# A change to a kernel

A Trainium2 kernel in raw Bass. Each change is traced through the code before it is run; then its result is given, and at the end why.

## The inputs

The reference program's inputs, by name, type and shape:

~~~text
x: float32 [8, 256, 256]
ctx_1024: float32 [8, 120, 256]
L0_xattn_Wq: float32 [256, 512]
L0_xattn_Wkv: float32 [256, 1024]
L0_xattn_null_kv: float32 [2, 64]
L0_xattn_ln_q_g: float32 [512]
L0_xattn_ln_q_b: float32 [512]
L0_xattn_ln_out_g: float32 [512]
L0_xattn_ln_out_b: float32 [512]
L0_xattn_Wout: float32 [512, 256]
L0_ffn_norm_weight: float32 [256]
L0_ffn_router_w: float32 [8, 256]
L0_ffn_router_b: float32 [8]
L0_ffn_fc1_w: float32 [8, 1024, 256]
L0_ffn_fc1_b: float32 [8, 1024]
L0_ffn_fc2_w: float32 [8, 256, 1024]
L0_ffn_fc2_b: float32 [8, 256]
~~~

## The kernel

This version passes the check below. Parts that the changes do not touch are left out, as marked.

~~~python
from contextlib import ExitStack
import concourse.bass as bass
from concourse import mybir
ALU = mybir.AluOpType
ACT = mybir.ActivationFunctionType
AX = mybir.AxisListType
F32 = mybir.dt.float32
F32R = mybir.dt.float32r
BF16 = mybir.dt.bfloat16
I32 = mybir.dt.int32
U32 = mybir.dt.uint32
P = 128
EPS = 1e-5
TOP_BIT = 30
FAR = 999.0
def steps(eng, n, stages, extra={}):
    lag = max(l for l, _ in stages)
    head = lag + 2
    pairs = (n - max(0, *(-l for l, _ in stages)) - head) // 2
    assert all(i < head or i >= head + 2 * max(pairs, 0) for i in extra)
    def step(i):
        for l, stage in stages:
            if 0 <= i - l < n:
                stage(i - l, (i - l) % 2, (i - l) // 2)
        if i in extra:
            extra[i]()
    for i in range(head):
        step(i)
    if pairs > 1:
        with eng.Fori(0, pairs) as j:
            for h in range(2):
                for l, stage in stages:
                    first = head + h - l
                    stage(2 * j + first, first % 2, j + first // 2)
    else:
        pairs = 0
    for i in range(head + 2 * pairs, n + lag):
        step(i)
def at_least(eng, sem, value):
    if isinstance(value, int) and value <= 0:
        return
    eng.wait_ge(sem, value)
def wait_apart(eng, sem, value, passes):
    at_least(eng, sem, value)
    if not isinstance(value, int):
        eng.sem_inc(passes)
def xattn_experts(nc, a, out, xn_dram):
    NB, NX, H = 8, 256, 256
    M = a["ctxT"].shape[-1]
    M1 = M + 1
    INNER = a["wq"].shape[-1]
    HEADS, HD = 8, INNER // 8
    C = INNER // P
    KH = H // P
    T = NB * NX
    NT = T // P
    E = a["w1T"].shape[0]
    FF = a["w1T"].shape[-1]
    FC = FF // P
    CAP = T // E
    CS = CAP // P
    ET = E * NT
    AHEAD = 3
    assert ET == P and CS == 2
    ctx = ExitStack()
    with ctx:
        def sb(name, shape, dt=F32):
            return ctx.enter_context(nc.sbuf_tensor(name, shape, dt))
        attention = ExitStack()
        def sba(name, shape, dt=F32):
            return attention.enter_context(nc.sbuf_tensor(name, shape, dt))
        def pb(name):
            return ctx.enter_context(nc.psum_tensor(name, [P, 512], F32))
        def sem(name):
            return ctx.enter_context(nc.semaphore(name))
        def sem2(name):
            return [sem(name + "_even"), sem(name + "_odd")]
# ... lines 78 to 135 left out
        w1 = sb("w1", [P, KH, FF])
        w2 = sb("w2", [P, FC, H])
        w1_hi = sb("w1_hi", [P, 2, KH, FF], F32R)
        w1_lo = sb("w1_lo", [P, 2, KH, FF], F32R)
        w2_hi = sb("w2_hi", [P, 2, FC, H], F32R)
        w2_lo = sb("w2_lo", [P, 2, FC, H], F32R)
        wk = sba("wk", [P, KH, INNER])
        wv = sba("wv", [P, KH, INNER])
        wq = sba("wq", [P, KH, INNER])
        wo = sba("wo", [P, C, H])
        bow = sba("bow", [P, C, P])
        gq = sba("gq", [P, INNER])
        bq = sba("bq", [P, INNER])
        wqsum = sba("wqsum", [P, KH])
        wqmean = sba("wqmean", [P, KH])
        cT = sba("cT", [P, 2 + AHEAD, KH, M])
        nkmax0 = sba("nkmax0", [P, 2, C])
        nkmax = sba("nkmax", [P, 2, C])
        nulld = sba("nulld", [P, 2, C])
        kexp = sba("kexp", [P, 2, C, M1])
        ksum = sba("ksum", [P, 2, C])
        krec = sba("krec", [P, 2, C])
        keT = sba("keT", [M1, INNER])
        vs = sba("vs", [M1, 2, INNER])
        kv = sba("kv", [P, NB, C, P])
        xT = sba("xT", [P, 2, KH, P])
        xs = sba("xs", [P, 2, H])
        xr = sba("xr", [P, 2, H])
        statx = sba("statx", [P, 2, 6])
        squares = sba("squares", [P, 2, INNER], BF16)
        sumsq = sba("sumsq", [P, 2, 1])
        stato = sba("stato", [P, 2, 6])
        mvx = sba("mvx", [P, 2, 2])
# ... lines 169 to 192 left out
        bank = [pb(f"bank{i}") for i in range(8)]
        s_wk = sem("s_wk")
        s_wv = sem("s_wv")
# ... lines 196 to 199 left out
        s_mean = sem("s_mean")
        s_wqsum = sem("s_wqsum")
        s_wqc = sem("s_wqc")
        s_const = sem("s_const")
        s_ctx = sem2("s_ctx")
        s_ctx_first = [sem(f"s_ctx_first{b}") for b in range(AHEAD)]
        s_k = sem("s_k")
        s_v = sem("s_v")
        s_kneg = sem("s_kneg")
        s_kexp = sem("s_kexp")
        s_vs = sem("s_vs")
        s_keT = sem("s_keT")
        s_keTs = sem("s_keTs")
        s_ctxkv = sem("s_ctxkv")
        s_ksum = sem("s_ksum")
        s_kv = sem("s_kv")
        s_x = sem2("s_x")
        s_xr = sem2("s_xr")
        s_eps = sem("s_eps")
        s_sq = sem("s_sq")
        s_var = sem("s_var")
        s_q = sem("s_q")
        s_rq = sem("s_rq")
        s_u = sem("s_u")
# ... lines 224 to 272 left out
        s_hml = sem("s_hml")
        s_y = sem("s_y")
        s_yb = sem("s_yb")
        s_ys = sem("s_ys")
        s_sc = sem2("s_sc")
        s_pass_dve, s_pass_pool, s_pass_sp = sem("s_pass_dve"), sem("s_pass_pool"), sem("s_pass_sp")
        def ctx_of(b, p):
            return cT[:, 2 + b if isinstance(b, int) and b < AHEAD else p]
        G = FC // 2
        def quarter(w, p, j):
            w = w[:] if p is None else w[:, p]
            rows, cols = w.shape[1], w.shape[2]
            if rows == KH:
                return w[:, j // 2, (j % 2) * (cols // 2):(j % 2 + 1) * (cols // 2)]
            return w[:, 2 * j:2 * j + 2, :]
        def bcast(ap, n):
            return ap.rearrange("(a n) -> a n", a=1).to_broadcast([P, n])
        PREP_BIAS = 1 + C
        PREP_MEAN = PREP_BIAS + KH + 1
        PREP_GAIN = PREP_MEAN + C
        PREP_DONE = PREP_GAIN + 1 + KH + C
        CONSTS = 9
        SM_PROB = 5
        ROUNDS = TOP_BIT // 2
        masks = bank[4][:, :].bitcast(BF16)
        SEL_RANKS, SEL_DONE = 2, 14
        def bit_counted(k):
            return 2 + 6 * k + 3
        BIT_MASKS = bit_counted(ROUNDS - 1) + 5
# ... lines 302 to 308 left out
        def _(sp):
            def ctx_load(b):
                if b >= AHEAD + 2:
                    sp.wait_ge(s_v, b - 1)
                into = ctx_of(b, b % 2)
                sp.dma_start(into, a["ctxT"][b]).then_inc(s_ctx_first[b] if b < AHEAD else s_ctx[b % 2], 16)
            def w_load(e, p, r):
                wait_apart(sp, s_w1l, 4 * e, s_pass_sp)
                sp.dma_start(w1[:], a["w1T"][e]).then_inc(s_w1, 16)
                wait_apart(sp, s_w2l, 4 * e, s_pass_sp)
                sp.dma_start(w2[:], a["w2T"][e]).then_inc(s_w2, 16)
            def x_load(t, p, r):
                wait_apart(sp, s_eps, 3 * (t - 1), s_pass_sp)
                wait_apart(sp, s_q, t - 1, s_pass_sp)
                sp.dma_start(xT[:, p], a["xT"][r][:, :, p * P:(p + 1) * P]).then_inc(s_x[p], 16)
                sp.dma_start(xs[:, p], a["x"][r][p * P:(p + 1) * P, :]).then_inc(s_x[p], 16)
            ctx_load(0)
            sp.dma_start(wk[:], a["wk"]).then_inc(s_wk, 16)
            sp.dma_start(nullk[:], a["nullk"]).then_inc(s_wk, 16)
            sp.dma_start(ident, a["ident"]).then_inc(s_ident, 16)
            sp.dma_start(wv[:], a["wv"]).then_inc(s_wv, 16)
            for p in range(2):
                sp.dma_start(vs[M:M1, p, :], a["nullv"]).then_inc(s_wv, 16)
            ctx_load(1)
            ctx_load(2)
            for dst, src in middle:
                sp.dma_start(dst, src).then_inc(s_mid, 16)
            for b in range(3, AHEAD + 2):
                ctx_load(b)
            for t in range(2):
                x_load(t, t, 0)
            for dst, src in late:
                sp.dma_start(dst, src).then_inc(s_late, 16)
            for b in range(AHEAD + 2, NB):
                ctx_load(b)
            w_load(0, 0, 0)
            def xr_load(t, p, r):
                wait_apart(sp, s_x1, t - 1, s_pass_sp)
                sp.dma_start(xr[:, p], a["x"][r][p * P:(p + 1) * P, :]).then_inc(s_xr[p], 16)
            def x1_store(t, p, r):
                wait_apart(sp, s_x1, t + 1, s_pass_sp)
                sp.dma_start(out[r][p * P:(p + 1) * P, :], x1[:, p]).then_inc(s_x1st[p], 16)
            def xn_store(t, p, r):
                wait_apart(sp, s_xn, t + 1, s_pass_sp)
                sp.dma_start(xn_dram[r][p * P:(p + 1) * P, :], xn[:, p]).then_inc(s_xnst[p], 16)
            steps(sp, NT, [(0, lambda t, p, r: None if isinstance(t, int) and t < 2 else x_load(t, p, r)),
                           (5, xr_load), (7, x1_store), (8, xn_store)])
            steps(sp, E - 1, [(0, lambda e, p, r: w_load(e + 1, 1 - p, r + p))])
        @block.tensor
        def _(pe):
            K, V, TK, CKV = bank[0], bank[1], bank[2], bank[3]
            mean_q, mean_o, bias_o = bank[4], bank[5], bank[6]
            def k_and_v(b, p, r):
                if isinstance(b, int) and b == 0:
                    pe.wait_ge(s_wk, 32)
                if isinstance(b, int) and b < AHEAD:
                    pe.wait_ge(s_ctx_first[b], 16)
                else:
                    pe.wait_ge(s_ctx[p], 16 * (r - 1 + p))
                at_least(pe, s_kexp, b)
                for c in range(C):
                    for k in range(KH):
                        mm = pe.matmul(K[:, c * M:(c + 1) * M], wk[:, k, c * P:(c + 1) * P], ctx_of(b, p)[:, k, :],
                                       start=(k == 0), stop=(k == KH - 1))
                mm.then_inc(s_k, 1)
                if isinstance(b, int) and b == 0:
                    pe.wait_ge(s_wv, 48)
                at_least(pe, s_vs, b)
                for k in range(KH):
                    mm = pe.matmul(V[0:M, :], ctx_of(b, p)[:, k, :], wv[:, k, :], start=(k == 0),
                                   stop=(k == KH - 1))
                mm.then_inc(s_v, 1)
            def k_turn(b, p, r):
                if isinstance(b, int) and b == 0:
                    pe.wait_ge(s_ident, 16)
                pe.wait_ge(s_kexp, b + 1)
                at_least(pe, s_keTs, b)
                for c in range(C):
                    mm = pe.transpose(TK[0:M1, c * P:(c + 1) * P], kexp[:, p, c, :], ident)
                mm.then_inc(s_keT, 1)
            def k_times_v(b, p, r):
                pe.wait_ge(s_keTs, b + 1)
                pe.wait_ge(s_vs, b + 1)
                at_least(pe, s_kv, b)
                for c in range(C):
                    mm = pe.matmul(CKV[:, c * P:(c + 1) * P], keT[:, c * P:(c + 1) * P],
                                   vs[:, p, c * P:(c + 1) * P], start=True, stop=True)
                mm.then_inc(s_ctxkv, 1)
            def query_mean():
                pe.wait_ge(s_mid, 16 * len(middle))
                for k in range(KH):
                    mm = pe.matmul(mean_q[:, 0:INNER], ones, wq[:, k, :], start=(k == 0), stop=(k == KH - 1))
                mm.then_inc(s_mean, 1)
            def bias_row():
                pe.wait_ge(s_prep, PREP_BIAS)
                for c in range(C):
                    mm = pe.matmul(bias_o[:, 0:H], bow[:, c, :], wo[:, c, :], start=(c == 0), stop=(c == C - 1))
                mm.then_inc(s_mean, 1)
            def output_mean():
                pe.wait_ge(s_prep, PREP_GAIN)
                for c in range(C):
                    mm = pe.matmul(mean_o[:, 0:H], ones, wo[:, c, :], start=(c == 0), stop=(c == C - 1))
                mm.then_inc(s_mean, 1)
            steps(pe, NB, [(1, k_turn), (0, k_and_v), (1, k_times_v)],
                  {1: query_mean, 2: bias_row, NB: output_mean})
            Q, O = bank[0:2], bank[2:4]
            TQ, TO, W, X = bank[4:8]
            def queries(t, p, r):
                pe.wait_ge(s_x[p], 32 * (r + 1))
                at_least(pe, s_u, t - 1)
                for k in range(KH):
                    mm = pe.matmul(Q[p][:, :], xT[:, p, k, :], wq[:, k, :], start=(k == 0), stop=(k == KH - 1))
                mm.then_inc(s_q, 1)
            def q_turn(t, p, r):
                pe.wait_ge(s_qe, t + 1)
                at_least(pe, s_qTs, t)
                for c in range(C):
                    mm = pe.transpose(TQ[:, c * P:(c + 1) * P], zq[:, p, c * P:(c + 1) * P], ident)
                mm.then_inc(s_qT, 1)
            def attend(t, p, r):
                pe.wait_ge(s_qTs, t + 1)
                if isinstance(t, int) and t < 2:
                    pe.wait_ge(s_kv, NB)
                at_least(pe, s_os, t - 1)
                for c in range(C):
                    mm = pe.matmul(O[p][:, c * P:(c + 1) * P], qT[:, c * P:(c + 1) * P], kv[:, r, c, :],
                                   start=True, stop=True)
                mm.then_inc(s_o, 1)
            def o_turn(t, p, r):
                pe.wait_ge(s_os, t + 1)
                at_least(pe, s_oTs, t)
                for c in range(C):
                    mm = pe.transpose(TO[:, c * P:(c + 1) * P], os_[:, p, c * P:(c + 1) * P], ident)
                mm.then_inc(s_oT, 1)
            def project(t, p, r):
                if isinstance(t, int) and t == 0:
                    pe.wait_ge(s_prep, PREP_DONE)
                pe.wait_ge(s_oTs, t + 1)
                at_least(pe, s_x1, t)
                for c in range(C):
                    mm = pe.matmul(W[:, 0:H], oT[:, c * P:(c + 1) * P], wo[:, c, :],
                                   start=(c == 0), stop=(c == C - 1))
                mm.then_inc(s_w, 1)
            def xn_turn(t, p, r):
                pe.wait_ge(s_xn, t + 1)
                at_least(pe, s_logit, t)
                for k in range(KH):
                    mm = pe.transpose(X[:, k * P:(k + 1) * P], xn[:, p, k * P:(k + 1) * P], ident)
                mm.then_inc(s_xnT, 1)
            def route(t, p, r):
                pe.wait_ge(s_xnTs, t + 1)
                for k in range(KH):
                    mm = pe.matmul(X[:, H:H + E], xnT[:, k * P:(k + 1) * P], rw[:, k, :],
                                   start=(k == 0), stop=(k == KH - 1))
                mm.then_inc(s_lg, 1)
            pe.wait_ge(s_kexp, NB)
            pe.wait_ge(s_vs, NB)
            pe.wait_ge(s_wqc, KH)
            steps(pe, NT, [(4, o_turn), (0, queries), (7, xn_turn), (3, attend), (2, q_turn), (7, route),
                           (4, project)])
            SEL = bank[0]
# ... lines 470 to 484 left out
            LIST, XE = bank[0], bank[1]
            HB, Y = bank[2:6], bank[6:8]
            def lists(e, p, r):
                pe.wait_ge(s_oh, (NT + 1) * (e + 1))
                at_least(pe, s_idx, 4 * e)
                for s in range(CS):
                    for t in range(NT):
                        mm = pe.matmul(LIST[:, 5 * s:5 * s + 5], onehot[:, t, s * P:(s + 1) * P],
                                       fields[:, t, :],
                                       start=(t == 0), stop=(t == NT - 1))
                mm.then_inc(s_il, 1)
            def xe_turn(e, p, r):
                pe.wait_ge(s_xe[p], 32 * (r + 1))
                at_least(pe, s_xes, KH * e)
                for s in range(CS):
                    for k in range(KH):
                        mm = pe.transpose(XE[:, k * CAP + s * P:k * CAP + (s + 1) * P],
                                          xe[:, p, s, k * P:(k + 1) * P], ident)
                mm.then_inc(s_xeT, 1)
# ... lines 504 to 533 left out
            stages += [(1, lambda e, p, r, g=g: second(g, e, p)) for g in range(G // 2)]
            stages += [(0, xe_turn)]
            stages += [(1, lambda e, p, r, g=g: second(g, e, p)) for g in range(G // 2, G)]
            steps(pe, E, stages)
        @block.vector
        def _(dve):
            K, CKV = bank[0], bank[3]
            mean_q, mean_o, bias_o = bank[4], bank[5], bank[6]
            dve.wait_ge(s_wk, 32)
            dve.tensor_scalar(nnullk[:], nullk[:], -1.0, None, ALU.mult).then_inc(s_prep, 1)
            dve.wait_ge(s_prep, 1)
            def bias_operands():
                dve.wait_ge(s_mid, 16 * len(middle))
                for c in range(C):
                    dve.tensor_scalar(bow[:, c, :], ones, bo[:, c:c + 1], float(NX), ALU.mult, ALU.mult)\
                       .then_inc(s_prep, 1)
            def centre_queries():
                dve.wait_ge(s_mean, 1)
                for k in range(KH):
                    dve.tensor_tensor(wq[:, k, :], wq[:, k, :], mean_q[:, 0:INNER], ALU.subtract)\
                       .then_inc(s_prep, 1)
            def gain_output():
                dve.wait_ge(s_wqsum, 1 + KH)
                dve.tensor_scalar(wqmean[:], wqsum[:], -1.0 / INNER, None, ALU.mult).then_inc(s_prep, 1)
                dve.wait_ge(s_mean, 2)
                for c in range(C):
                    dve.tensor_scalar(wo[:, c, :], wo[:, c, :], go[:, c:c + 1], None, ALU.mult)\
                       .then_inc(s_prep, 1)
            def centre_output():
                dve.tensor_copy(bout[:], bias_o[:, 0:H]).then_inc(s_prep, 1)
                for k in range(KH):
                    dve.tensor_scalar(rw[:, k, :], rw[:, k, :], nw[:, k:k + 1], None, ALU.mult)\
                       .then_inc(s_prep, 1)
                dve.wait_ge(s_mean, 3)
                for c in range(C):
                    dve.scalar_tensor_tensor(out=wo[:, c, :], in0=mean_o[:, 0:H], scalar=-float(NX) / INNER,
                                             in1=wo[:, c, :], op0=ALU.mult, op1=ALU.add).then_inc(s_prep, 1)
            def k_max(b, p, r):
                dve.wait_ge(s_k, b + 1)
                at_least(dve, s_kexp, b - 1)
                dve.tensor_reduce(nkmax0[:, p, :], K[:, 0:C * M].rearrange("q (c m) -> q c m", c=C), AX.X,
                                  ALU.max, negate=True).then_inc(s_kneg, 1)
                dve.wait_ge(s_kneg, 3 * b + 1)
                dve.tensor_tensor(nkmax[:, p, :], nkmax0[:, p, :], nnullk[:], ALU.min).then_inc(s_kneg, 1)
                dve.wait_ge(s_kneg, 3 * b + 2)
                dve.tensor_tensor(nulld[:, p, :], nkmax[:, p, :], nullk[:], ALU.add).then_inc(s_kneg, 1)
            def kv_scale(b, p, r):
                if isinstance(b, int) and b == 0:
                    dve.wait_ge(s_const, CONSTS)
                dve.wait_ge(s_kexp, b + 1)
                dve.tensor_tensor(ksum[:, p, :], ksum[:, p, :], kexp[:, p, :, M], ALU.add).then_inc(s_ksum, 1)
                dve.wait_ge(s_ksum, 2 * b + 1)
                dve.reciprocal(krec[:, p, :], ksum[:, p, :]).then_inc(s_ksum, 1)
# ... lines 587 to 590 left out
                    ins = dve.scalar_tensor_tensor(
                        out=kv[part, b, :, part],
                        in0=CKV[part, :].rearrange("q (c d) -> q c d", c=C)[:, :, part], scalar=8.0,
                        in1=krec[part, p, :].unsqueeze(2).to_broadcast([HD, C, HD]),
                        op0=ALU.mult, op1=ALU.mult)
                ins.then_inc(s_kv, 1)
            steps(dve, NB, [(0, k_max), (1, kv_scale)],
                  {1: bias_operands, 2: centre_queries, NB - 1: gain_output, NB: centre_output})
            Q, O = bank[0:2], bank[2:4]
            W, X = bank[6:8]
            heads = "q (h d) -> q h d"
            def x_stats(t, p, r):
                dve.wait_ge(s_x[p], 32 * (r + 1))
                dve.bn_stats(statx[:, p, :], xs[:, p, :]).then_inc(s_eps, 1)
            def x_aggr(t, p, r):
                wait_apart(dve, s_eps, 3 * t + 1, s_pass_dve)
                dve.bn_aggr(mvx[:, p, :], statx[:, p, :]).then_inc(s_eps, 1)
            def x_eps(t, p, r):
                dve.wait_ge(s_eps, 3 * t + 2)
                dve.tensor_scalar(epsx[:, p, :], mvx[:, p, 1:2], EPS, EPS, ALU.add, ALU.mult).then_inc(s_eps, 1)
            def q_var(t, p, r):
                dve.wait_ge(s_sq, t + 1)
                dve.wait_ge(s_eps, 3 * t + 3)
                at_least(dve, s_rq, t - 1)
                dve.scalar_tensor_tensor(out=varq[:, p, :], in0=sumsq[:, p, :], scalar=1.0 / INNER,
                                         in1=epsx[:, p, :], op0=ALU.mult, op1=ALU.add).then_inc(s_var, 1)
            def q_norm(t, p, r):
                dve.wait_ge(s_rq, t + 1)
                at_least(dve, s_qT, t - 1)
                dve.scalar_tensor_tensor(out=zq[:, p, :], in0=Q[p][:, :], scalar=rq[:, p, :], in1=gq[:],
                                         op0=ALU.mult, op1=ALU.mult).then_inc(s_u, 1)
            def q_max(t, p, r):
                dve.wait_ge(s_zb, t + 1)
                at_least(dve, s_qe, t - 1)
                dve.tensor_reduce(nqmax[:, p, :], zq[:, p, :].rearrange(heads, d=HD), AX.X, ALU.max, negate=True)\
                   .then_inc(s_qmax, 1)
            def q_rec(t, p, r):
                dve.wait_ge(s_qe, t + 1)
                dve.reciprocal(qrec[:, p, :], qsum[:, p, :]).then_inc(s_qrec, 1)
            def o_scale(t, p, r):
                dve.wait_ge(s_o, t + 1)
                dve.wait_ge(s_qrec, t + 1)
                at_least(dve, s_oT, t - 1)
                at_least(dve, s_ro, t - 1)
                dve.tensor_tensor(os_[:, p, :].rearrange(heads, d=HD), O[p][:, :].rearrange(heads, d=HD),
                                  qrec[:, p, :].unsqueeze(2).to_broadcast([P, HEADS, HD]), ALU.mult)\
                   .then_inc(s_os, 1)
            def o_stats(t, p, r):
                dve.wait_ge(s_os, t + 1)
                dve.bn_stats(stato[:, p, :], os_[:, p, :]).then_inc(s_ostat, 1)
            def o_aggr(t, p, r):
                wait_apart(dve, s_ostat, 3 * t + 1, s_pass_dve)
                dve.bn_aggr(mvo[:, p, :], stato[:, p, :]).then_inc(s_ostat, 1)
            def o_var(t, p, r):
                dve.wait_ge(s_ostat, 3 * t + 2)
                dve.tensor_scalar(varo[:, p, :], mvo[:, p, 1:2], EPS, None, ALU.add).then_inc(s_ostat, 1)
            def residual(t, p, r):
                dve.wait_ge(s_w, t + 1)
                dve.wait_ge(s_ro, t + 1)
                dve.wait_ge(s_xb, t + 1)
                at_least(dve, s_r1, 2 * (t - 1))
                at_least(dve, s_xn, t - 1)
                at_least(dve, s_x1st[p], 16 * r)
                dve.scalar_tensor_tensor(out=x1[:, p, :], in0=W[:, 0:H], scalar=ro[:, p, :], in1=xr[:, p, :],
                                         op0=ALU.mult, op1=ALU.add).then_inc(s_x1, 1)
            def x1_stats(t, p, r):
                dve.wait_ge(s_x1, t + 1)
                dve.bn_stats(stat1[:, p, :], x1[:, p, :]).then_inc(s_x1stat, 1)
            def x1_aggr(t, p, r):
                wait_apart(dve, s_x1stat, 3 * t + 1, s_pass_dve)
                dve.bn_aggr(mv1[:, p, :], stat1[:, p, :]).then_inc(s_x1stat, 1)
            def x1_var(t, p, r):
                dve.wait_ge(s_x1stat, 3 * t + 2)
                dve.tensor_scalar(var1[:, p, :], mv1[:, p, 1:2], 1.0 + EPS, EPS * EPS, ALU.mult, ALU.add)\
                   .then_inc(s_x1stat, 1)
            def take_logits(t, p, r):
                dve.wait_ge(s_lg, t + 1)
                dve.tensor_tensor(logit[:, :, t], X[:, H:H + E],
                                  rb[:], ALU.add).then_inc(s_logit, 1)
# ... lines 670 to 727 left out
            def one_hots(e, tiles):
                at_least(dve, s_il, e)
                for t in tiles:
                    dve.tensor_scalar(onehot[:, t, :], slotsb[:], slot[:, bass.ds(e * NT + t, 1)], None,
                                      ALU.is_equal).then_inc(s_oh, 1)
            def take_fields(e, p, r):
                at_least(dve, s_il, e)
                dve.tensor_copy(fields[:], list5[:, bass.ds(e * NT, NT), :]).then_inc(s_oh, 1)
# ... lines 736 to 764 left out
            LIST, XE, Y = bank[0], bank[1], bank[6:8]
            def take_lists(e, p, r):
                dve.wait_ge(s_il, e + 1)
                at_least(dve, s_ys, CS * (e - 1))
                dve.tensor_copy(listed[:, p, :, :], LIST[:, 0:5 * CS].rearrange("q (s f) -> q s f", f=5))\
                   .then_inc(s_idx, 1)
                dve.wait_ge(s_idx, 4 * e + 1)
                dve.tensor_tensor(idx[:, p, :], listed[:, p, :, 0], listed[:, p, :, 1], ALU.add).then_inc(s_idx, 1)
                dve.tensor_tensor(ghm[:, p, :], listed[:, p, :, 2], listed[:, p, :, 3], ALU.add).then_inc(s_idx, 1)
                dve.wait_ge(s_idx, 4 * e + 3)
                dve.tensor_tensor(ge[:, p, :], ghm[:, p, :], listed[:, p, :, 4], ALU.add).then_inc(s_idx, 1)
            def xe_low(e, p, r):
                dve.wait_ge(s_xeh, e + 1)
                for k in range(KH):
                    dve.scalar_tensor_tensor(out=xeT_lo[:, k, :], in0=XE[:, k * CAP:(k + 1) * CAP],
                                             scalar=nw[:, k:k + 1], in1=xeT_hi[:, k, :].bitcast(F32),
                                             op0=ALU.mult, op1=ALU.subtract).then_inc(s_xes, 1)
            def split_hm(e, g):
                dve.wait_ge(s_hmh, G * e + g + 1)
                dve.tensor_tensor(hm_lo[:, 2 * g:2 * g + 2, :], hm[:, 2 * g:2 * g + 2, :],
                                  hm_hi[:, 2 * g:2 * g + 2, :].bitcast(F32), ALU.subtract).then_inc(s_hml, 1)
            def w1_low(e, p, r):
                if isinstance(e, int) and e < 2:
                    return
                for j in range(4):
                    dve.wait_ge(s_w1h, 4 * e + j + 1)
                    dve.tensor_tensor(quarter(w1_lo, p, j), quarter(w1, None, j),
                                      quarter(w1_hi, p, j).bitcast(F32), ALU.subtract).then_inc(s_w1l, 1)
            def add_bias(s, e, p, r):
                dve.wait_ge(s_y, CS * e + s + 1)
                if s == 0:
                    at_least(dve, s_ys, CS * (e - 1))
                    at_least(dve, s_sc[p], 32 * r)
                    dve.tensor_copy(idx_back[:, p, :], idx[:, p, :]).then_inc(s_back, 1)
                dve.tensor_tensor(yb[:, p, s, :], Y[s][:, 0:H], b2[:, e, :], ALU.add).then_inc(s_yb, 1)
# ... lines 800 to 805 left out
                       (1, lambda e, p, r: add_bias(1, e, p, r))]
            dve.wait_ge(s_sel, SEL_DONE)
            take_fields(0, 0, 0)
            steps(dve, E, stages)
        @block.scalar
        def _(act):
            K, V, TK = bank[0], bank[1], bank[2]
            def k_exp(b, p, r):
                act.wait_ge(s_kneg, 3 * (b + 1))
                at_least(act, s_keT, b - 1)
                at_least(act, s_ksum, 2 * (b - 1))
                for c in range(C):
                    act.activation(kexp[:, p, c, 0:M], K[:, c * M:(c + 1) * M], ACT.Exp,
                                   bias=nkmax[:, p, c:c + 1], accum_out=ksum[:, p, c:c + 1])
                act.activation(kexp[:, p, :, M], nulld[:, p, :], ACT.Exp).then_inc(s_kexp, 1)
            def v_copy(b, p, r):
                act.wait_ge(s_v, b + 1)
                at_least(act, s_ctxkv, b - 1)
                act.activation(vs[0:M, p, :], V[0:M, :], ACT.Copy).then_inc(s_vs, 1)
            def keT_copy(b, p, r):
                act.wait_ge(s_keT, b + 1)
                at_least(act, s_ctxkv, b)
                act.activation(keT[:], TK[0:M1, :], ACT.Copy).then_inc(s_keTs, 1)
            def sum_query_rows():
                act.wait_ge(s_prep, PREP_BIAS + KH)
                for k in range(KH):
                    act.activation(squares[:, k, :], wq[:, k, :], ACT.Copy, accum_out=wqsum[:, k:k + 1])\
                       .then_inc(s_wqsum, 1)
            def centre_query_rows():
                act.wait_ge(s_prep, PREP_MEAN)
                for k in range(KH):
                    act.activation(wq[:, k, :], wq[:, k, :], ACT.Identity, bias=wqmean[:, k:k + 1])\
                       .then_inc(s_wqc, 1)
            act.wait_ge(s_const, 1)
            act.activation(warm[:], mhalf[:, 0:1], ACT.Exp).then_inc(s_wqsum, 1)
            steps(act, NB, [(1, keT_copy), (0, k_exp), (0, v_copy)],
                  {2: sum_query_rows, NB: centre_query_rows})
            Q = bank[0:2]
            TQ, TO, W, X = bank[4:8]
            def q_squares(t, p, r):
                act.wait_ge(s_q, t + 1)
                at_least(act, s_var, t - 1)
                act.activation(squares[:, p, :], Q[p][:, :], ACT.Square, accum_out=sumsq[:, p, :]).then_inc(s_sq, 1)
            def q_exp(t, p, r):
                act.wait_ge(s_qmax, t + 1)
                at_least(act, s_qrec, t - 1)
                for h in range(HEADS):
                    part = zq[:, p, h * HD:(h + 1) * HD]
                    ins = act.activation(part, part, ACT.Exp, bias=nqmax[:, p, h:h + 1],
                                         accum_out=qsum[:, p, h:h + 1])
                ins.then_inc(s_qe, 1)
            def qT_copy(t, p, r):
                act.wait_ge(s_qT, t + 1)
                at_least(act, s_o, t)
                act.activation(qT[:], TQ[:, :], ACT.Copy).then_inc(s_qTs, 1)
            def oT_copy(t, p, r):
                act.wait_ge(s_oT, t + 1)
                at_least(act, s_w, t)
                act.activation(oT[:], TO[:, :], ACT.Copy).then_inc(s_oTs, 1)
            def xn_scale(t, p, r):
                act.wait_ge(s_r1, 2 * (t + 1))
                act.wait_ge(s_x1, t + 1)
                at_least(act, s_xnT, t - 1)
                at_least(act, s_xnst[p], 16 * r)
                act.activation(xn[:, p, :], x1[:, p, :], ACT.Identity, bias=nm1[:, p, :], scale=r1[:, p, :]).then_inc(s_xn, 1)
            def xnT_copy(t, p, r):
                act.wait_ge(s_xnT, t + 1)
                at_least(act, s_lg, t)
                act.activation(xnT[:], X[:, 0:H], ACT.Copy).then_inc(s_xnTs, 1)
            steps(act, NT, [(2, q_exp), (4, oT_copy), (7, xnT_copy), (0, q_squares), (6, xn_scale),
                            (2, qT_copy)])
            act.wait_ge(s_sm, 2)
            act.activation(prob[:], logit[:], ACT.Exp).then_inc(s_lexp, 1)
            def w1_high(e, p, r):
                for j in range(4):
                    if j == 0:
                        act.wait_ge(s_w1, 16 * (e + 1))
                        at_least(act, s_h, G * (e - 1))
                    act.activation(quarter(w1_hi, p, j), quarter(w1, None, j), ACT.Copy).then_inc(s_w1h, 1)
            def w2_high(e, p, r):
                for j in range(4):
                    if j == 0:
                        act.wait_ge(s_w2, 16 * (e + 1))
                        at_least(act, s_y, CS * (e - 1))
                    act.activation(quarter(w2_hi, p, j), quarter(w2, None, j), ACT.Copy).then_inc(s_w2h, 1)
            for e in range(2):
                w1_high(e, e, 0)
                w2_high(e, e, 0)
            XE, HB = bank[1], bank[2:6]
            def xe_high(e, p, r):
                act.wait_ge(s_xeT, e + 1)
                at_least(act, s_h, G * e)
                for k in range(KH):
                    ins = act.activation(xeT_hi[:, k, :], XE[:, k * CAP:(k + 1) * CAP], ACT.Copy,
                                         scale=nw[:, k:k + 1])
                ins.then_inc(s_xeh, 1)
            def gelu(e, g):
                act.wait_ge(s_h, G * e + g + 1)
                at_least(act, s_hml, G * (e - 1) + g + 1)
                for f in range(2 * g, 2 * g + 2):
                    ins = act.activation(hm[:, f, :], HB[g % 4][:, (f % 2) * CAP:(f % 2 + 1) * CAP], ACT.Gelu,
                                         bias=b1[:, bass.ds(e, 1), f])
                ins.then_inc(s_hm, 1)
            def hm_high(e, g):
                act.wait_ge(s_hm, G * e + g + 1)
                if g == 0:
                    at_least(act, s_y, CS * e)
                act.activation(hm_hi[:, 2 * g:2 * g + 2, :], hm[:, 2 * g:2 * g + 2, :], ACT.Copy)\
                   .then_inc(s_hmh, 1)
            def weigh(e, p, r):
                for s in range(CS):
                    act.wait_ge(s_yb, CS * e + s + 1)
                    if s == 0:
                        at_least(act, s_sc[p], 32 * r)
                    act.activation(ys[:, p, s, :], yb[:, p, s, :], ACT.Copy, scale=ge[:, p, s:s + 1])\
                       .then_inc(s_ys, 1)
            def later(split):
                return lambda e, p, r: None if isinstance(e, int) and e < 2 else split(e, p, r)
# ... lines 924 to 928 left out
            steps(act, E, stages)
        @block.gpsimd
        def _(pool):
            pool.memset(mhalf[:], -0.5).then_inc(s_const, 1)
            pool.memset(count[:, 0:1], float(P)).then_inc(s_const, 1)
            pool.memset(kv[:], 0.0).then_inc(s_const, 1)
            pool.wait_ge(s_mid, 16 * len(middle))
            for i in range(4):
                pool.tensor_copy(constb[:, i, :], const[:, i, :]).then_inc(s_const, 1)
            pool.tensor_copy(slotsb[:], slots[:]).then_inc(s_const, 1)
            pool.tensor_copy(list5[:, :, 0:2], tokid[:]).then_inc(s_const, 1)
            def q_root(t, p, r):
                pool.wait_ge(s_var, t + 1)
                at_least(pool, s_u, t - 1)
                pool.tensor_tensor(rq[:, p, :], varq[:, p, :], mhalf[:, 0:1], ALU.pow).then_inc(s_rq, 1)
            def q_bias(t, p, r):
                pool.wait_ge(s_u, t + 1)
                pool.tensor_tensor(zq[:, p, :], zq[:, p, :], bq[:], ALU.add).then_inc(s_zb, 1)
            def o_root(t, p, r):
                pool.wait_ge(s_ostat, 3 * (t + 1))
                at_least(pool, s_x1, t - 1)
                pool.tensor_tensor(ro[:, p, :], varo[:, p, :], mhalf[:, 0:1], ALU.pow).then_inc(s_ro, 1)
            def x_bias(t, p, r):
                pool.wait_ge(s_xr[p], 16 * (r + 1))
                pool.tensor_tensor(xr[:, p, :], xr[:, p, :], bout[:], ALU.add).then_inc(s_xb, 1)
            def x1_root(t, p, r):
                pool.wait_ge(s_x1stat, 3 * (t + 1))
                at_least(pool, s_xn, t - 1)
                pool.tensor_tensor(r1[:, p, :], var1[:, p, :], mhalf[:, 0:1], ALU.pow).then_inc(s_r1, 1)
                wait_apart(pool, s_r1, 2 * t + 1, s_pass_pool)
                pool.tensor_scalar(nm1[:, p, :], mv1[:, p, 0:1], r1[:, p, :], -1.0, ALU.mult, ALU.mult)\
                    .then_inc(s_r1, 1)
# ... lines 961 to 966 left out
            def gather(e, p, r):
                at_least(pool, s_xeT, e - 1)
                wait_apart(pool, s_idx, 4 * (e + 1), s_pass_pool)
                for s in range(CS):
                    pool.indirect_dma_start(
                        xe[:, p, s, :], None, xn_rows,
                        bass.IndirectOffsetOnAxis(ap=idx[:, p, s:s + 1].bitcast(U32), axis=0)).then_inc(s_xe[p], 16)
            def scatter(e, p, r):
                if p == 0:
                    at_least(pool, s_sc[1], 32 * r)
                else:
                    pool.wait_ge(s_sc[0], 32 * (r + 1))
                wait_apart(pool, s_back, e + 1, s_pass_pool)
                wait_apart(pool, s_ys, CS * (e + 1), s_pass_pool)
                for s in range(CS):
                    pool.indirect_dma_start(
                        out_rows, bass.IndirectOffsetOnAxis(ap=idx_back[:, p, s:s + 1].bitcast(U32), axis=0),
                        ys[:, p, s, :], None, compute_op=ALU.add).then_inc(s_sc[p], 16)
            def w1_low(e, p, j):
                pool.wait_ge(s_w1h, 4 * e + j + 1)
                pool.tensor_tensor(quarter(w1_lo, p, j), quarter(w1, None, j), quarter(w1_hi, p, j).bitcast(F32),
                                   ALU.subtract).then_inc(s_w1l, 1)
            def w2_low(e, p, r):
                for j in range(4):
                    pool.wait_ge(s_w2h, 4 * e + j + 1)
                    pool.tensor_tensor(quarter(w2_lo, p, j), quarter(w2, None, j),
                                       quarter(w2_hi, p, j).bitcast(F32), ALU.subtract).then_inc(s_w2l, 1)
# ... lines 994 to 1004 left out
def build(nc, args, out):
    xn_dram = nc.dram_tensor("xn_rows", (8, 256, 256), F32, kind="Internal").ap()
    xattn_experts(nc, args, out, xn_dram)
def kernel(**inputs):
# ... lines 1009 to 1022 left out
    def rows(w):
        return w.reshape(-1, 128, w.shape[-1]).transpose(1, 0, 2)
    named = {
# ... lines 1026 to 1031 left out
        "nullk": _np.tile(i["L0_xattn_null_kv"][0], 2)[:, None].repeat(4, 1),
        "nullv": _np.tile(i["L0_xattn_null_kv"][1], 8)[None, :],
# ... lines 1034 to 1053 left out
    for name, value in named.items():
        value = _np.ascontiguousarray(value)
        arrays[f"in_{name}_dram"] = value
        args[name] = nc.dram_tensor(f"in_{name}_dram", value.shape, _mybir.dt.from_np(value.dtype),
                                    kind="ExternalInput").ap()
    out = nc.dram_tensor("out_0_dram", (8, 256, 256), F32, kind="ExternalOutput").ap()
# ... lines 1060 to 1063 left out
~~~

## The check

Each version is built for the chip and then run in the instruction-level simulator with its race detector on. The run must end, and the outputs must be finite and agree with the reference within bounds. A version can fail by a data race, a semaphore race, a deadlock, NaN or inf, wrong values, a read of memory that it has not written, or a refusal by the build. The simulator fills memory that was never written with NaN and refuses most reads of bytes that still belong to an earlier tile.

## Change 1, to the kernel above

~~~diff
--- before.py
+++ after.py
@@ -61,7 +61,8 @@
     CS = CAP // P
     ET = E * NT
     AHEAD = 3
-    assert ET == P and CS == 2
+    WHOLE = 2
+    assert ET == P and CS == 2 and FF == 2 * INNER
     ctx = ExitStack()
     with ctx:
         def sb(name, shape, dt=F32):
@@ -139,6 +140,8 @@
         w1_lo = sb("w1_lo", [P, 2, KH, FF], F32R)
         w2_hi = sb("w2_hi", [P, 2, FC, H], F32R)
         w2_lo = sb("w2_lo", [P, 2, FC, H], F32R)
+        wk_hi, wv_hi = w1_hi[:, 0, :, 0:INNER], w1_hi[:, 0, :, INNER:2 * INNER]
+        wk_lo, wv_lo = w1_lo[:, 0, :, 0:INNER], w1_lo[:, 0, :, INNER:2 * INNER]
         wk = sba("wk", [P, KH, INNER])
         wv = sba("wv", [P, KH, INNER])
         wq = sba("wq", [P, KH, INNER])
@@ -149,6 +152,8 @@
         wqsum = sba("wqsum", [P, KH])
         wqmean = sba("wqmean", [P, KH])
         cT = sba("cT", [P, 2 + AHEAD, KH, M])
+        cT_hi = sba("cT_hi", [P, 2, KH, M], F32R)
+        cT_lo = sba("cT_lo", [P, 2, KH, M], F32R)
         nkmax0 = sba("nkmax0", [P, 2, C])
         nkmax = sba("nkmax", [P, 2, C])
         nulld = sba("nulld", [P, 2, C])
@@ -203,6 +208,10 @@
         s_const = sem("s_const")
         s_ctx = sem2("s_ctx")
         s_ctx_first = [sem(f"s_ctx_first{b}") for b in range(AHEAD)]
+        s_wkvh = sem("s_wkvh")
+        s_wkvl = sem("s_wkvl")
+        s_ch = sem("s_ch")
+        s_cl = sem("s_cl")
         s_k = sem("s_k")
         s_v = sem("s_v")
         s_kneg = sem("s_kneg")
@@ -356,27 +365,45 @@
             steps(sp, E - 1, [(0, lambda e, p, r: w_load(e + 1, 1 - p, r + p))])
         @block.tensor
         def _(pe):
-            K, V, TK, CKV = bank[0], bank[1], bank[2], bank[3]
+            K, V, TK, CKV = (bank[0], bank[7]), bank[1], bank[2], bank[3]
             mean_q, mean_o, bias_o = bank[4], bank[5], bank[6]
-            def k_and_v(b, p, r):
-                if isinstance(b, int) and b == 0:
-                    pe.wait_ge(s_wk, 32)
-                if isinstance(b, int) and b < AHEAD:
+            def keys(b, p, r):
+                at_least(pe, s_kexp, b - 1)
+                if isinstance(b, int) and b < WHOLE:
+                    if b == 0:
+                        pe.wait_ge(s_wk, 32)
                     pe.wait_ge(s_ctx_first[b], 16)
-                else:
-                    pe.wait_ge(s_ctx[p], 16 * (r - 1 + p))
-                at_least(pe, s_kexp, b)
-                for c in range(C):
+                    for c in range(C):
+                        for k in range(KH):
+                            mm = pe.matmul(K[p][:, c * M:(c + 1) * M], wk[:, k, c * P:(c + 1) * P], cT[:, 2 + b, k, :],
+                                           start=(k == 0), stop=(k == KH - 1))
+                    mm.then_inc(s_k, 1)
+                    return
+                if isinstance(b, int) and b == WHOLE:
+                    pe.wait_ge(s_wkvl, 2)
+                pe.wait_ge(s_cl, b - WHOLE + 1)
+                for c in range(C):
+                    into, col = K[p][:, c * M:(c + 1) * M], slice(c * P, (c + 1) * P)
                     for k in range(KH):
-                        mm = pe.matmul(K[:, c * M:(c + 1) * M], wk[:, k, c * P:(c + 1) * P], ctx_of(b, p)[:, k, :],
-                                       start=(k == 0), stop=(k == KH - 1))
+                        pe.matmul(into, wk_hi[:, k, col], cT_lo[:, p, k, :], start=(k == 0), stop=False)
+                        pe.matmul(into, wk_hi[:, k, col], cT_hi[:, p, k, :], start=False, stop=False)
+                        mm = pe.matmul(into, wk_lo[:, k, col], cT_hi[:, p, k, :], start=False, stop=(k == KH - 1))
                 mm.then_inc(s_k, 1)
-                if isinstance(b, int) and b == 0:
-                    pe.wait_ge(s_wv, 48)
+            def values(b, p, r):
                 at_least(pe, s_vs, b)
+                if isinstance(b, int) and b < WHOLE:
+                    if b == 0:
+                        pe.wait_ge(s_wv, 48)
+                    for k in range(KH):
+                        mm = pe.matmul(V[0:M, :], cT[:, 2 + b, k, :], wv[:, k, :], start=(k == 0), stop=(k == KH - 1))
+                    mm.then_inc(s_v, 1)
+                    return
+                if isinstance(b, int) and b == WHOLE:
+                    pe.wait_ge(s_wkvl, 4)
                 for k in range(KH):
-                    mm = pe.matmul(V[0:M, :], ctx_of(b, p)[:, k, :], wv[:, k, :], start=(k == 0),
-                                   stop=(k == KH - 1))
+                    pe.matmul(V[0:M, :], cT_hi[:, p, k, :], wv_lo[:, k, :], start=(k == 0), stop=False)
+                    pe.matmul(V[0:M, :], cT_hi[:, p, k, :], wv_hi[:, k, :], start=False, stop=False)
+                    mm = pe.matmul(V[0:M, :], cT_lo[:, p, k, :], wv_hi[:, k, :], start=False, stop=(k == KH - 1))
                 mm.then_inc(s_v, 1)
             def k_turn(b, p, r):
                 if isinstance(b, int) and b == 0:
@@ -409,7 +436,7 @@
                 for c in range(C):
                     mm = pe.matmul(mean_o[:, 0:H], ones, wo[:, c, :], start=(c == 0), stop=(c == C - 1))
                 mm.then_inc(s_mean, 1)
-            steps(pe, NB, [(1, k_turn), (0, k_and_v), (1, k_times_v)],
+            steps(pe, NB, [(0, keys), (1, k_turn), (0, values), (1, k_times_v)],
                   {1: query_mean, 2: bias_row, NB: output_mean})
             Q, O = bank[0:2], bank[2:4]
             TQ, TO, W, X = bank[4:8]
@@ -537,7 +564,7 @@
             steps(pe, E, stages)
         @block.vector
         def _(dve):
-            K, CKV = bank[0], bank[3]
+            K, CKV = (bank[0], bank[7]), bank[3]
             mean_q, mean_o, bias_o = bank[4], bank[5], bank[6]
             dve.wait_ge(s_wk, 32)
             dve.tensor_scalar(nnullk[:], nullk[:], -1.0, None, ALU.mult).then_inc(s_prep, 1)
@@ -571,7 +598,7 @@
             def k_max(b, p, r):
                 dve.wait_ge(s_k, b + 1)
                 at_least(dve, s_kexp, b - 1)
-                dve.tensor_reduce(nkmax0[:, p, :], K[:, 0:C * M].rearrange("q (c m) -> q c m", c=C), AX.X,
+                dve.tensor_reduce(nkmax0[:, p, :], K[p][:, 0:C * M].rearrange("q (c m) -> q c m", c=C), AX.X,
                                   ALU.max, negate=True).then_inc(s_kneg, 1)
                 dve.wait_ge(s_kneg, 3 * b + 1)
                 dve.tensor_tensor(nkmax[:, p, :], nkmax0[:, p, :], nnullk[:], ALU.min).then_inc(s_kneg, 1)
@@ -594,7 +621,19 @@
                         in1=krec[part, p, :].unsqueeze(2).to_broadcast([HD, C, HD]),
                         op0=ALU.mult, op1=ALU.mult)
                 ins.then_inc(s_kv, 1)
-            steps(dve, NB, [(0, k_max), (1, kv_scale)],
+            def ctx_split(b, p, r):
+                if isinstance(b, int) and b < WHOLE:
+                    return
+                if isinstance(b, int) and b < AHEAD:
+                    dve.wait_ge(s_ctx_first[b], 16)
+                else:
+                    dve.wait_ge(s_ctx[p], 16 * (r - 1 + p))
+                if not (isinstance(b, int) and b < WHOLE + 2):
+                    dve.wait_ge(s_v, b - 1)
+                dve.tensor_copy(cT_hi[:, p], ctx_of(b, p)).then_inc(s_ch, 1)
+                dve.wait_ge(s_ch, b - WHOLE + 1)
+                dve.tensor_tensor(cT_lo[:, p], ctx_of(b, p), cT_hi[:, p].bitcast(F32), ALU.subtract).then_inc(s_cl, 1)
+            steps(dve, NB, [(0, k_max), (-1, ctx_split), (1, kv_scale)],
                   {1: bias_operands, 2: centre_queries, NB - 1: gain_output, NB: centre_output})
             Q, O = bank[0:2], bank[2:4]
             W, X = bank[6:8]
@@ -838,6 +877,10 @@
                        .then_inc(s_wqc, 1)
             act.wait_ge(s_const, 1)
             act.activation(warm[:], mhalf[:, 0:1], ACT.Exp).then_inc(s_wqsum, 1)
+            for k, (w, hi) in enumerate(((wk, wk_hi), (wv, wv_hi))):
+                act.wait_ge(s_wk if k == 0 else s_wv, 32 if k == 0 else 48)
+                for h in range(KH):
+                    act.activation(hi[:, h, :], w[:, h, :], ACT.Copy).then_inc(s_wkvh, 1)
             steps(act, NB, [(1, keT_copy), (0, k_exp), (0, v_copy)],
                   {2: sum_query_rows, NB: centre_query_rows})
             Q = bank[0:2]
@@ -932,6 +975,11 @@
             pool.memset(mhalf[:], -0.5).then_inc(s_const, 1)
             pool.memset(count[:, 0:1], float(P)).then_inc(s_const, 1)
             pool.memset(kv[:], 0.0).then_inc(s_const, 1)
+            for k, (w, hi, lo) in enumerate(((wk, wk_hi, wk_lo), (wv, wv_hi, wv_lo))):
+                for h in range(KH):
+                    pool.wait_ge(s_wkvh, KH * k + h + 1)
+                    pool.tensor_tensor(lo[:, h, :], w[:, h, :], hi[:, h, :].bitcast(F32), ALU.subtract)\
+                        .then_inc(s_wkvl, 1)
             pool.wait_ge(s_mid, 16 * len(middle))
             for i in range(4):
                 pool.tensor_copy(constb[:, i, :], const[:, i, :]).then_inc(s_const, 1)
~~~

### Trace

1. Hunks in order.
- Constants: `WHOLE = 2`, with `FF == 2 * INNER` added to the assert.
- Aliases: `wk_hi`, `wv_hi` in `w1_hi[:, 0]`; `wk_lo`, `wv_lo` in `w1_lo[:, 0]`.
- New SBUF tensors `cT_hi`, `cT_lo`, two slots each, F32R.
- New semaphores `s_wkvh`, `s_wkvl`, `s_ch`, `s_cl`.
- Tensor engine: `K` becomes `(bank[0], bank[7])`; `k_and_v` splits into `keys` and `values`; `keys` waits `s_kexp` at `b - 1` instead of `b`; three split products from batch 2 on; new stage order.
- Vector engine: the same `K` pair, `k_max` reads `K[p]`, new `ctx_split` at lag -1.
- Scalar engine: a preamble of four copies into `wk_hi` and `wv_hi`, placed after the `warm` activation.
- GpSimd: four subtractions into `wk_lo` and `wv_lo`, before the wait on `s_mid`.

2. Does the assert hold? `pe.matmul(Q[p][:, :], ..., wq[:, k, :])` fills 512 columns, so INNER is 512 and C is 4. `quarter` covers `w2` by four pairs of rows, so FC is 8 and FF is 1024, which is 2 × 512. The aliases cover columns 0:512 and 512:1024 of slot 0. Closed.

3. Do the aliases meet the expert weights? The next writer of `w1_hi[:, 0]` is `w1_high(0, 0)`, after the attention steps of the scalar queue. Those wait on `s_q`, which `queries` increments after every `keys` and `values` on the tensor queue; the Trainium skill says matmuls start and complete in program order. The GpSimd `w1_low` waits on `s_w1h`, hence comes later still. Closed.

4. Weight split counts. KH is 2. The scalar engine makes `s_wkvh` 1, 2 for wk after `s_wk` 32, then 3, 4 for wv after `s_wv` 48. GpSimd waits `KH * k + h + 1`: 1, 2, 3, 4, and makes `s_wkvl` 1 to 4. `keys(2)` waits 2 and `values(2)` waits 4, so both hi and lo are written before their first reads. GpSimd touches SBUF only. The scalar preamble needs `s_const` 1, which the first memset gives before GpSimd waits on it, so no cycle arises. `s_const` still reaches 3 + 4 + 2 = 9.

5. `ctx_split` through `steps`: n = 8, lag 1, head 3, pairs = (8 - 1 - 3) // 2 = 2. Extras 1, 2, 7, 8 satisfy the assert (below 3 or at least 7). Step 1 splits batch 2, step 2 batch 3, the loop splits 4 to 7 (`first` = 4 + h), and steps 7 and 8 split none.
- Batch 2 waits `s_ctx_first[2]`. Batch 3 waits `s_ctx[1]` at 16 × (1 - 1 + 1) = 16. Batch 4 waits `s_ctx[0]` 16, batch 5 `s_ctx[1]` 32, batch 6 `s_ctx[0]` 32, batch 7 `s_ctx[1]` 48. These agree with the loads.
- `s_ch` gets one increment per split, and the wait is `b - WHOLE + 1`: 1 at batch 2, 3 at batch 4, 6 at batch 7.
- Slot reuse: `dve.wait_ge(s_v, b - 1)` at batch 4 waits 3, meaning `values(2)`, which follows `keys(2)` on the tensor queue. Both readers of slot 0 are finished.
- Load 5 over `cT` slot 1 waits `s_v` 4, so `values(3)` and the split before it are over.

6. Is there a cycle between the queues? In step i the vector engine's `ctx_split(i + 1)` needs `values(i - 1)`. That needs `v_copy(i - 2)` and tensor work of step i - 1, whose `k_turn(i - 2)` needs `k_exp(i - 2)`. All of it depends on `k_max` of earlier steps. No cycle.

7. Accumulation groups. In `keys`, group c finishes all six products before group c + 1 starts. The next start clears written-bits over the bank but not data, so the finished columns stay. `values` is one group per batch. Closed. Whether F32R matmuls of M columns meet some rule on M is something the Trainium skill does not say; the value of M is left open here.

8. The two K banks, reader by reader. The writer is `K[p]`: batch 0 to bank 0, batch 1 to bank 7, batch 2 to bank 0. `k_max` reads `K[p]` of the vector block, the same banks. The other reader is `k_exp`: `act.activation(kexp[:, p, c, 0:M], K[:, c * M:(c + 1) * M], ACT.Exp, ...)`. Its block begins `K, V, TK = bank[0], bank[1], bank[2]`, and the only hunk in the scalar block is the preamble at `warm`. So `k_exp` still reads bank 0 for every batch. Batch 1 then takes its maximum from bank 7 and its exponentials from bank 0.

9. Is the batch 1 read of bank 0 ordered against the next write there? `keys(2)` writes bank 0. Its waits are `s_kexp` at 1 (met by `k_exp(0)`), `s_wkvl` at 2 and `s_cl` at 1. Earlier on the tensor queue come `keys(1)`, `k_turn(0)`, `values(1)` with `s_vs` 1, `k_times_v(0)` with `s_keTs` 1 and `s_vs` 1, and `query_mean` on `s_mid`.
- `s_cl` 1 comes from `ctx_split(2)`, which follows `k_max(1)` on the vector queue and waits only on a load and its own `s_ch`. It does not wait on `k_exp(1)`.
- `k_exp(1)` waits `s_kneg` 6, `s_keT` at 0 and `s_ksum` at 0, the last two skipped. It waits on nothing that comes after `keys(2)`.
So the four reads of `k_exp(1)` and the matmuls of `keys(2)` into bank 0 stand without order. The removed wait `at_least(pe, s_kexp, b)` ordered exactly this pair. The Trainium skill's PSUM page says that a TensorE write and a ScalarE read on one bank and quadrant together are a collision, whatever the address.

10. Does the same pair recur? `k_exp(3)` against `keys(4)`, where the wait is `s_kexp` 3, meets only `k_exp(2)`. The same goes for 5 and 6. The fault repeats through the loop.

11. Handover to the next phase: `pe.wait_ge(s_kexp, NB)` precedes `queries`, and `xn_turn` into bank 7 comes later. Every K reader is then done. No other phase-one user of bank 7 appears in the printed lines.

12. What the wrong bank does to the numbers: `k_exp(1)` takes the exponentials of batch 0's scores, or partly batch 2's, with batch 1's maximum as bias. That is finite stale data, so the odd batches' keys would also be wrong. This would only show in the comparison at the end.

13. Space grows by 32 × M bytes per partition, small; the left-out allocations prevent a total.

14. Ranking. The missing order between `k_exp(1)` and `keys(2)` on bank 0 exists on every schedule and is met at batch 1, while the simulator runs. Wrong values for odd batches follow from the same unaltered line, but only at the end. The forecast is a data race on PSUM bank 0.

Verdict before the run: it fails with a data race (chance of passing: 3 in 100).

### Result

The version failed with a data race.

~~~text
PsumBankConflict: PSUM bank conflict (core 0): PE WRITE(bank0) and the earlier Activation READ(bank0) both use PSUM bank 0, partitions 0-31, and nothing orders them: the earlier instruction is Activation instruction #16 and engine PE is only synchronized with Activation instructions through #12.
Prior Instruction I-3694 : ACT Activation out=[dt.float32@kexp_set+847:[[968, 128], [1, 120]], dt.float32@ksum_set+7:[[8, 128], [1, 1]]] in=[dt.float32@bank0_set+360:[[512, 128], [1, 120]], dt.float32@nkmax_set+7:[[8, 128], [1, 1]], 1, 0] func=ActivationFunctionType.Exp 
Current Instruction I-367 :  PE Matmult wait:S[s_cl]>=1 out=[dt.float32@bank0_set:[[512, 128], [1, 120]]] in=[dt.float32r@cT_lo_set:[[480, 128], [1, 120]], dt.float32r@w1_hi_set:[[4096, 128], [1, 128]]] start_tensor_calc=True stop_tensor_calc=False tile_size=(128, 128) tile_position=(0, 0) 
~~~

## Trying a fix

Steps 8 and 9 found this fault. The earlier read, Activation #16, is `k_exp(1)` at c = 3: kexp offset 847 = 484 + 363, bank0 offset 360. PE's `s_cl`>=1 write is `keys(2)`, synchronized only through #12, `keT_copy(0)`. The scalar block needs the pair and `K[p]`.

~~~diff
--- before.py
+++ after.py
@@ -849,5 +849,5 @@
         @block.scalar
         def _(act):
-            K, V, TK = bank[0], bank[1], bank[2]
+            K, V, TK = (bank[0], bank[7]), bank[1], bank[2]
             def k_exp(b, p, r):
                 act.wait_ge(s_kneg, 3 * (b + 1))
@@ -855,5 +855,5 @@
                 at_least(act, s_ksum, 2 * (b - 1))
                 for c in range(C):
-                    act.activation(kexp[:, p, c, 0:M], K[:, c * M:(c + 1) * M], ACT.Exp,
+                    act.activation(kexp[:, p, c, 0:M], K[p][:, c * M:(c + 1) * M], ACT.Exp,
                                    bias=nkmax[:, p, c:c + 1], accum_out=ksum[:, p, c:c + 1])
                 act.activation(kexp[:, p, :, M], nulld[:, p, :], ACT.Exp).then_inc(s_kexp, 1)
~~~

`k_exp(b)` now reads the bank that `keys(b)` filled. The next writer there, `keys(b + 2)`, waits for `s_kexp` at b + 1, which is `k_exp(b)` finished. No count or space total moves, and `s_kexp` at NB still guards bank 7 before `xn_turn`. The maximum and the exponentials now use the same scores. What remains is a fault hidden behind the first: the split products after batch 2, the weight aliases, or a left-out user of bank 7. Chance of passing: 88 in 100.

The patched version passed the check.

The pass confirms that nothing the check sees is left unordered on either K bank, and that the outputs agree with the reference; the patched version was not run on a chip. Both hunks went in together, so neither is proven alone. The patch cures the fault: it adds no wait, keeps the relaxed wait and the second bank, and gives nothing up. Putting the wait on `s_kexp` at `b` back instead would order the reported pair, but the odd batches would still take their exponentials from the wrong bank.

## Why change 1 failed

The deciding rule is the one in the message and in step 9: a TensorE write and a ScalarE read on one bank and quadrant conflict when nothing orders them. Before the change the single bank was protected by `at_least(pe, s_kexp, b)`. On a chip an overlap of the two would raise a collision error and could return wrong data to the read, and the wrong scores for odd batches would spoil the result even without an overlap.

The trace in hindsight. The forecast was right. Step 8 decided it by following every reader of `K` into the scalar block, whose `K` line and `k_exp` were unaltered, and step 9 by showing that `keys(2)` waits for `k_exp(0)` only; both hold. Recounted: two loop pairs, `s_ctx` waits 16, 16, 32, 32, 48 for batches 3 to 7, `s_ch` waits 1, 3, 6 at batches 2, 4 and 7, `s_const` 9.

The message settles M as 120, left open in step 7, and so 3840 bytes of growth per partition in step 13. That the failing version was built and ran as far as the conflict settles that its tensors fit. The pass of the patched version bears out the weight aliases, the split counts and the handover of steps 3 to 7 and 11 as far as the check reaches. Step 12's "finite stale data" was not run for the later odd batches and is a guess about their exponents. The repeat at batches 3 and 5 in step 10 was not run in the failing version.

To carry over. When a change doubles a buffer, such as a PSUM bank, and relaxes the writer's wait to match, check that every engine's block that reads the buffer, including blocks with their own local name for it, selects the copy that the writer filled for that batch.
